# A change to a kernel

A Trainium2 kernel in raw Bass. Each change is traced through the code before it is run; then its result is given, and at the end why.

## The inputs

From the reference program:

~~~python
kernel_name = 'mk_rec_standalone_d1_rec_r8_8d88cc'
_drawn_inputs = setup_inputs
def setup_inputs(seed: int=0):
    np.random.seed(seed)
    _w = jnp.asarray
    def _rec_inputs():
        import jax
        import jax.numpy as jnp
        _rk = jax.random.key(seed)
        r_x = -0.000125008 + 0.999885 * jax.random.normal(jax.random.fold_in(_rk, 1), (2048, 32, 64), jnp.float32)
        return r_x
    r_x = _rec_inputs()
    def _L0_rec_setup():
        import jax, jax.numpy as jnp
        import numpy as np
        B, N_FEAT, D = (2048, 32, 64)
        HID1, HID2, HOF = (1024, 512, 64)
        OUT = 1
        N_PAIRS = N_FEAT * (N_FEAT - 1) // 2
        EPS = 1e-05
        def _batchnorm(h, g, beta):
            m = jnp.mean(h, axis=0)
            v = jnp.var(h, axis=0)
            return g * (h - m) * jax.lax.rsqrt(v + EPS) + beta
        _IU, _JU = np.triu_indices(N_FEAT, k=1)
        key = jax.random.key(seed)
        ks = jax.random.split(key, 16)
        s = 0.02
        return {'x': jax.random.normal(ks[0], (B, N_FEAT, D), dtype=jnp.float32), 'W1': jax.random.normal(ks[1], (N_FEAT * D, HID1), dtype=jnp.float32) * s, 'b1': jnp.zeros((HID1,), jnp.float32), 'g1': jnp.ones((HID1,), jnp.float32), 'beta1': jnp.zeros((HID1,), jnp.float32), 'W2': jax.random.normal(ks[2], (HID1, HID2), dtype=jnp.float32) * s, 'b2': jnp.zeros((HID2,), jnp.float32), 'g2': jnp.ones((HID2,), jnp.float32), 'beta2': jnp.zeros((HID2,), jnp.float32), 'W3': jax.random.normal(ks[3], (HID2, HOF), dtype=jnp.float32) * s, 'b3': jnp.zeros((HOF,), jnp.float32), 'Wc': jax.random.normal(ks[4], (HOF + N_PAIRS, OUT), dtype=jnp.float32) * s, 'bc': jnp.zeros((OUT,), jnp.float32)}
    _L0_rec_all = _L0_rec_setup()
    _L0_rec_in = {k: v for k, v in _L0_rec_all.items() if k in ('W1', 'b1', 'g1', 'beta1', 'W2', 'b2', 'g2', 'beta2', 'W3', 'b3', 'Wc', 'bc')}
    del _L0_rec_all
    return {'r_x': r_x, 'L0_rec_W1': _L0_rec_in['W1'], 'L0_rec_b1': _L0_rec_in['b1'], 'L0_rec_g1': _L0_rec_in['g1'], 'L0_rec_beta1': _L0_rec_in['beta1'], 'L0_rec_W2': _L0_rec_in['W2'], 'L0_rec_b2': _L0_rec_in['b2'], 'L0_rec_g2': _L0_rec_in['g2'], 'L0_rec_beta2': _L0_rec_in['beta2'], 'L0_rec_W3': _L0_rec_in['W3'], 'L0_rec_b3': _L0_rec_in['b3'], 'L0_rec_Wc': _L0_rec_in['Wc'], 'L0_rec_bc': _L0_rec_in['bc']}
def setup_inputs(seed=0):
    import zlib
    import numpy as np
    out = dict(_drawn_inputs(seed))
    spreads = {'L0_rec_b1': (0.0, 2.0),
     'L0_rec_g1': (1.0, 0.6),
     'L0_rec_beta1': (0.0, 2.0),
     'L0_rec_b2': (0.0, 2.0),
     'L0_rec_g2': (1.0, 0.6),
     'L0_rec_beta2': (0.0, 0.8),
     'L0_rec_b3': (0.0, 2.0)}
    factors = {'L0_rec_W1': 2.777, 'L0_rec_W2': 2.77, 'L0_rec_W3': 2.716}
    for name, (base, spread) in spreads.items():
        noise = np.random.default_rng([zlib.crc32(name.encode()), seed]).standard_normal(out[name].shape)
        drawn = base * np.exp(spread * noise) if base else spread * noise
        out[name] = jnp.asarray(drawn.astype(out[name].dtype))
    for name, factor in factors.items():
        out[name] = (out[name] * factor).astype(out[name].dtype)
    return out
~~~

## The kernel

This version passes the check below.

~~~python
import concourse.bass as bass
from concourse import mybir
from contextlib import ExitStack
FP32 = mybir.dt.float32
FP32R = mybir.dt.float32r
ALU = mybir.AluOpType
ACT = mybir.ActivationFunctionType
AX = mybir.AxisListType
P = 128
B, NF, D = 2048, 32, 64
F = NF * D
H1, H2, HO = 1024, 512, 64
EPS = 1e-5
NT = 512
TILES = B // NT
KT = F // P
DK = P // NF
HALF = H1 // 2
MT = HALF // P
K2 = H1 // P
M2 = H2 // P
XT_SLOTS = 8
HL_SLOTS = 4
W_STAGE = 4
BLKS = NT // 32
COLS = B // P
LAG = 5
def build(nc, x, W1, b1, g1, beta1, W2, b2, g2, beta2, W3, b3, Wc, bc, out):
    ctx = ExitStack()
    with ctx:
        def sb(name, shape, dt=FP32):
            return ctx.enter_context(nc.sbuf_tensor(name, shape, dt))
        def sem(name):
            return ctx.enter_context(nc.semaphore(name))
        w_hl = sb("w_hl", [P, KT, 2, HALF], FP32R)
        x_hl = sb("x_hl", [P, HL_SLOTS, 2, NT], FP32R)
        xT = sb("xT", [P, XT_SLOTS, NT])
        x_raw = sb("x_raw", [P, BLKS, NT])
        h1 = sb("h1", [P, K2, TILES, NT])
        w_raw = sb("w_raw", [P, W_STAGE, HALF])
        h2 = x_raw[:, :, :].rearrange("p (m n) c -> p m n c", m=M2)
        pair_sum = h1[:, K2 - 1, :, :]
        pair_prod = h1[:, K2 - 2, :, :]
        ident = sb("ident", [P, P])
        ones = sb("ones", [P, P])
        c_raw = sb("c_raw", [P, NF])
        c_mask = sb("c_mask", [P, DK])
        c_full = sb("c_full", [P, NF, DK])
        c_hl = sb("c_hl", [P, 2, P], FP32R)
        NPAR = 3 * K2 + 3 * M2
        par_rows = sb("par_rows", [NPAR, P])
        par = sb("par", [P, NPAR])
        b1_c, g1_c, be1_c = (par[:, i * K2:(i + 1) * K2] for i in range(3))
        b2_c, g2_c, be2_c = (par[:, 3 * K2 + i * M2:3 * K2 + (i + 1) * M2] for i in range(3))
        w3 = sb("w3", [P, M2, HO])
        w3p = sb("w3p", [P, HO])
        wc_b = sb("wc_b", [P, HO])
        b3_b = sb("b3_b", [P, HO])
        bc_b = sb("bc_b", [P, 1])
        w3c = sb("w3c", [P, M2])
        k3 = sb("k3", [P, 1])
        kc = sb("kc", [P, 1])
        st1 = sb("st1", [P, K2, TILES, 6])
        st2 = sb("st2", [P, M2, TILES, 6])
        mv1 = sb("mv1", [P, K2, 2])
        mv2 = sb("mv2", [P, M2, 2])
        ve = sb("ve", [P, K2])
        sd = sb("sd", [P, K2])
        r0 = sb("r0", [P, K2])
        nt = sb("nt", [P, K2])
        a1 = sb("a1", [P, K2])
        c1 = sb("c1", [P, K2])
        b2f = sb("b2f", [P, M2])
        a2 = sb("a2", [P, M2])
        v2 = sb("v2", [P, M2])
        s2 = sb("s2", [P, M2])
        s2s = sb("s2s", [P, 1])
        y_pair = sb("y_pair", [P, COLS])
        y_sb = sb("y_sb", [P, COLS])
        ps = [ctx.enter_context(nc.psum_tensor(f"ps{i}", [P, NT], FP32)) for i in range(8)]
        ps_y, ps_m = ps[6], ps[7]
        ps_par = ps_m[:, 0:NPAR]
        ps_b2 = ps_m[:, 64:64 + M2]
        ps_k = ps_m[:, 96:97]
        x_loaded = sem("x_loaded")
        w_loaded = [sem(f"w_loaded{i}") for i in range(W_STAGE)]
        w2b_loaded = sem("w2b_loaded")
        c_loaded = sem("c_loaded")
        par_loaded = sem("par_loaded")
        l3_loaded = sem("l3_loaded")
        y_stored = sem("y_stored")
        pool_set = sem("pool_set")
        par_turned = sem("par_turned")
        par_ready = sem("par_ready")
        c_split = sem("c_split")
        c_built = sem("c_built")
        turned = sem("turned")
        x_hi = sem("x_hi")
        x_lo = sem("x_lo")
        w_hi = sem("w_hi")
        w_lo = sem("w_lo")
        pe_steps = sem("pe_steps")
        m_done = sem("m_done")
        prod_done = sem("prod_done")
        sum_done = sem("sum_done")
        h1_ready = sem("h1_ready")
        st1_done = sem("st1_done")
        yp_done = sem("yp_done")
        yp_saved = sem("yp_saved")
        ve_ready = sem("ve_ready")
        sd_ready = sem("sd_ready")
        a1_ready = sem("a1_ready")
        w2_hi = sem("w2_hi")
        w2_lo = sem("w2_lo")
        h_hi = sem("h_hi")
        h_lo = sem("h_lo")
        pe_steps2 = sem("pe_steps2")
        b2_done = sem("b2_done")
        b2_ready = sem("b2_ready")
        m2_done = sem("m2_done")
        h2_ready = sem("h2_ready")
        v2_ready = sem("v2_ready")
        s2_ready = sem("s2_ready")
        y_done = sem("y_done")
        y_ready = sem("y_ready")
        dve_chain = sem("dve_chain")
        x_v = x.rearrange("(g j c) i d -> c g j (i d)", g=4, j=32)
        w1_v = W1.rearrange("(i t e) n -> t i e n", t=KT, e=DK)
        steps = TILES * KT
        VE = [K2 // 2, K2 // 2, M2 - 1, 1]
        block = ctx.enter_context(nc.Block())
        @block.sync
        def _(sp):
            def load_x(n):
                for q in range(4):
                    for cc in range(4):
                        src = x_v[n * 4 + cc, :, :, q * NT:(q + 1) * NT].rearrange("g j f -> j g f")
                        sp.dma_start(x_raw[32 * q:32 * q + 32, 4 * cc:4 * cc + 4, :], src).then_inc(x_loaded, 16)
            def load_w1(s, k):
                if s or k >= W_STAGE:
                    sp.wait_ge(w_hi, s * KT + k - W_STAGE + 1)
                    sp.wait_ge(w_lo, s * KT + k - W_STAGE + 1)
                sp.dma_start(w_raw[:, k % W_STAGE, :],
                             w1_v[k, :, :, s * HALF:(s + 1) * HALF]).then_inc(w_loaded[k % W_STAGE], 16)
            for s in range(2):
                if s:
                    sp.wait_ge(turned, steps)
                load_x(0)
                for k in range(KT):
                    load_w1(s, k)
                with sp.Fori(1, TILES) as n:
                    sp.wait_ge(turned, n * KT + s * steps)
                    load_x(n)
            for k in range(K2 // 2):
                sp.wait_ge(w_hi, KT + KT - W_STAGE + k + 1)
                sp.wait_ge(w_lo, KT + KT - W_STAGE + k + 1)
                sp.dma_start(w_raw[:, k, :], W2[k * P:(k + 1) * P, :]).then_inc(w_loaded[k], 16)
            sp.wait_ge(x_hi, 2 * steps)
            sp.wait_ge(x_lo, 2 * steps)
            sp.dma_start(xT[:, 0:K2 // 2, :],
                         W2[H1 // 2:H1, :].rearrange("(k p) n -> p k n", p=P)).then_inc(w2b_loaded, 16)
            sp.wait_ge(y_ready, 1)
            sp.dma_start(out.rearrange("(p c) o -> p (c o)", c=COLS), y_sb[:, :]).then_inc(y_stored, 16)
            sp.wait_ge(y_stored, 16)
        @block.gpsimd
        def _(pool):
            pool.memset(c_raw[:, :], 0.0).then_inc(pool_set, 1)
            pool.memset(ident[:, :], 0.0).then_inc(pool_set, 1)
            pool.memset(ones[:, :], 1.0).then_inc(pool_set, 1)
            pool.wait_ge(pool_set, 3)
            pool.affine_select(out=ident[:, :], in_=ident[:, :], compare_op=ALU.not_equal, fill=1.0, base=0,
                               pattern=[[-1, P]], channel_multiplier=1).then_inc(pool_set, 1)
            for s in range(2):
                for k in range(KT):
                    pool.wait_ge(w_loaded[k % W_STAGE], 16 * (s * KT // W_STAGE + k // W_STAGE + 1))
                    pool.wait_ge(w_hi, s * KT + k + 1)
                    if s:
                        pool.wait_ge(pe_steps, steps - KT + k + 1)
                    pool.tensor_tensor(w_hl[:, k, 1, :], w_raw[:, k % W_STAGE, :],
                                       w_hl[:, k, 0, :].bitcast(FP32), ALU.subtract).then_inc(w_lo, 1)
        @block.scalar
        def _(act):
            act.wait_ge(pool_set, 3)
            for i in range(NF - 1):
                at = HO + i * (2 * NF - i - 1) // 2
                src = Wc[at:at + NF - 1 - i, :].rearrange("a o -> o a").to_broadcast([DK, NF - 1 - i])
                act.dma_start(c_raw[DK * i:DK * i + DK, i + 1:NF], src).then_inc(c_loaded, 16)
            for i, v in enumerate((b1, g1, beta1)):
                act.dma_start(par_rows[i * K2:(i + 1) * K2, :],
                              v.rearrange("(m p) -> m p", p=P)).then_inc(par_loaded, 16)
            for i, v in enumerate((b2, g2, beta2)):
                act.dma_start(par_rows[3 * K2 + i * M2:3 * K2 + (i + 1) * M2, :],
                              v.rearrange("(m p) -> m p", p=P)).then_inc(par_loaded, 16)
            act.dma_start(w3[:, :, :], W3.rearrange("(m p) h -> p m h", p=P)).then_inc(l3_loaded, 16)
            act.dma_start(wc_b[:, :], Wc[0:HO, :].rearrange("a o -> o a").to_broadcast([P, HO])).then_inc(l3_loaded, 16)
            act.dma_start(b3_b[:, :], b3.rearrange("(o a) -> o a", o=1).to_broadcast([P, HO])).then_inc(l3_loaded, 16)
            act.dma_start(bc_b[:, :], bc.rearrange("(o a) -> o a", o=1).to_broadcast([P, 1])).then_inc(l3_loaded, 16)
            act.wait_ge(c_built, 1)
            act.copy(c_hl[:, 0, :], c_full[:, :, :].rearrange("p j e -> p (j e)")).then_inc(c_split, 1)
            def hi_of_w1(s, k):
                act.wait_ge(w_loaded[k % W_STAGE], 16 * (s * KT // W_STAGE + k // W_STAGE + 1))
                if s:
                    act.wait_ge(pe_steps, steps - KT + k + 1)
                act.copy(w_hl[:, k, 0, :], w_raw[:, k % W_STAGE, :]).then_inc(w_hi, 1)
            def hi_of_x(u, k, first):
                act.wait_ge(turned, u * KT + k + 1)
                if not (first and k < HL_SLOTS):
                    act.wait_ge(pe_steps, u * KT + k - HL_SLOTS + 1)
                act.copy(x_hl[:, k % HL_SLOTS, 0, :], xT[:, k % XT_SLOTS, :]).then_inc(x_hi, 1)
            def relu1(s, u, n):
                for m in range(MT):
                    if m < MT - 1:
                        act.wait_ge(m_done, (u - 1) * (MT - 1) + m + 1)
                    else:
                        act.wait_ge(pe_steps, u * KT)
                    act.activation(h1[:, s * MT + m, n, :], ps[m][:, :], ACT.Relu,
                                   bias=b1_c[:, s * MT + m:s * MT + m + 1]).then_inc(h1_ready, 1)
            for s in range(2):
                for k in range(KT):
                    if s and k == HL_SLOTS - 1:
                        relu1(0, TILES, TILES - 1)
                    hi_of_w1(s, k)
                    hi_of_x(s * TILES, k, s == 0)
                with act.Fori(1, TILES) as n:
                    u = n + s * TILES
                    for k in range(KT):
                        if k == HL_SLOTS - 1:
                            if s == 0:
                                act.wait_ge(par_ready, 1)
                            else:
                                act.wait_ge(yp_saved, 1)
                            relu1(s, u, n - 1)
                        hi_of_x(u, k, False)
            def root(n):
                act.wait_ge(ve_ready, n + 1)
                act.activation(sd[:, 0:VE[n]], ve[:, 0:VE[n]], ACT.Sqrt).then_inc(sd_ready, 1)
            def hi_of_w2(k):
                act.wait_ge(a1_ready, 1 + k // (K2 // 2))
                if k < K2 // 2:
                    act.wait_ge(w_loaded[k], 16 * (2 * KT // W_STAGE + 1))
                    act.wait_ge(pe_steps, 2 * steps - KT + K2)
                    src = w_raw[:, k, :]
                else:
                    act.wait_ge(w2b_loaded, 16)
                    src = xT[:, k - K2 // 2, :]
                act.activation(w_hl[:, k, 0, :], src, ACT.Copy, scale=a1[:, k:k + 1]).then_inc(w2_hi, 1)
            def hi_of_h1(n, k, first):
                if first:
                    act.wait_ge(pe_steps, 2 * steps - KT + K2 + k + 1)
                    if k >= K2 // 2:
                        act.wait_ge(h1_ready, 2 * TILES * MT)
                else:
                    act.wait_ge(pe_steps2, (n - 1) * K2 + k + 1)
                act.copy(w_hl[:, K2 + k, 0, :], h1[:, k, n, :]).then_inc(h_hi, 1)
            def relu2(n):
                for m in range(M2):
                    if m < M2 - 1:
                        act.wait_ge(m2_done, n * (M2 - 1) + m + 1)
                    else:
                        act.wait_ge(pe_steps2, (n + 1) * K2)
                    act.activation(h2[:, m, n, :], ps[m][:, :], ACT.Relu, bias=b2f[:, m:m + 1]).then_inc(h2_ready, 1)
            root(0)
            for k in range(K2 // 2):
                hi_of_w2(k)
            for k in range(K2 // 2):
                hi_of_h1(0, k, True)
            relu1(1, 2 * TILES, TILES - 1)
            for k in range(K2 // 2, K2):
                hi_of_h1(0, k, True)
            root(1)
            for k in range(K2 // 2, K2):
                hi_of_w2(k)
            act.wait_ge(b2_ready, 1)
            with act.Fori(1, TILES) as n:
                for k in range(K2):
                    if k == K2 - 1:
                        relu2(n - 1)
                    hi_of_h1(n, k, False)
            for m in range(M2):
                act.wait_ge(m2_done, (TILES - 1) * (M2 - 1) + m + 1)
                act.activation(h2[:, m, TILES - 1, :], ps[m][:, :], ACT.Relu, bias=b2f[:, m:m + 1]).then_inc(h2_ready, 1)
                if m >= M2 - 2:
                    root(m - M2 + 4)
        @block.tensor
        def _(pe):
            pe.wait_ge(pool_set, 4)
            pe.wait_ge(par_loaded, 96)
            pe.transpose(ps_par, par_rows[:, :], ident[0:NPAR, 0:NPAR]).then_inc(par_turned, 1)
            def three(acc, w_hi_ap, w_lo_ap, x_hi_ap, x_lo_ap, start, stop):
                pe.matmul(acc, w_hi_ap, x_hi_ap, start=start, stop=False)
                pe.matmul(acc, w_hi_ap, x_lo_ap, start=False, stop=False)
                return pe.matmul(acc, w_lo_ap, x_hi_ap, start=False, stop=stop)
            def step1(s, u, k, first_in_sweep):
                hi, lo = x_hl[:, k % HL_SLOTS, 0, :], x_hl[:, k % HL_SLOTS, 1, :]
                pe.wait_ge(x_hi, u * KT + k + 1)
                pe.wait_ge(x_lo, u * KT + k + 1)
                if first_in_sweep:
                    pe.wait_ge(w_hi, s * KT + k + 1)
                    pe.wait_ge(w_lo, s * KT + k + 1)
                for m in range(MT):
                    if k == 0 and not (s == 0 and first_in_sweep):
                        pe.wait_ge(h1_ready, (u - 1) * MT + m + 1)
                    cols = slice(m * P, (m + 1) * P)
                    mm = three(ps[m][:, :], w_hl[:, k, 0, cols], w_hl[:, k, 1, cols], hi, lo, k == 0, k == KT - 1)
                    if k == KT - 1 and m < MT - 1:
                        mm.then_inc(m_done, 1)
                if s == 0:
                    if first_in_sweep and k == 0:
                        pe.wait_ge(c_split, 2)
                    if not (first_in_sweep and k < 2):
                        pe.wait_ge(prod_done, u * KT + k - 1)
                    mm = three(ps[4 + k % 2][:, :], c_hl[:, 0, :], c_hl[:, 1, :], hi, lo, True, True)
                mm.then_inc(pe_steps, 1)
            for s in range(2):
                for k in range(KT):
                    step1(s, s * TILES, k, True)
                    if s and k == 7:
                        pe.wait_ge(sum_done, TILES * (KT - 1))
                        for c in range(COLS):
                            mm = pe.matmul(ps_y[:, c:c + 1], pair_sum[:, c // 4, (c % 4) * P:(c % 4 + 1) * P],
                                           ones[:, 0:1], start=True, stop=True)
                        mm.then_inc(yp_done, 1)
                with pe.Fori(1, TILES) as n:
                    for k in range(KT):
                        step1(s, n + s * TILES, k, False)
            def step2(n, k, first, m_from=0, m_to=M2):
                pe.wait_ge(h_hi, n * K2 + k + 1)
                pe.wait_ge(h_lo, n * K2 + k + 1)
                if first:
                    pe.wait_ge(w2_hi, k + 1)
                    pe.wait_ge(w2_lo, k + 1)
                for m in range(m_from, m_to):
                    if k == 0:
                        if first:
                            pe.wait_ge(h1_ready, (2 * TILES - 1) * MT + m + 1)
                        else:
                            pe.wait_ge(h2_ready, (n - 1) * M2 + m + 1)
                    cols = slice(m * P, (m + 1) * P)
                    mm = three(ps[m][:, :], w_hl[:, k, 0, cols], w_hl[:, k, 1, cols],
                               w_hl[:, K2 + k, 0, :], w_hl[:, K2 + k, 1, :], k == 0, k == K2 - 1)
                    if k == K2 - 1 and (m < M2 - 1 or m_from):
                        mm.then_inc(m2_done, 1)
                    elif m == M2 - 1 and not m_from:
                        mm.then_inc(pe_steps2, 1)
            for k in range(K2):
                step2(0, k, True)
                if k == K2 // 2:
                    pe.wait_ge(a1_ready, 2)
                    for m in range(M2):
                        for kk in range(K2):
                            w = w_raw[:, kk, m * P:(m + 1) * P] if kk < K2 // 2 else \
                                xT[:, kk - K2 // 2, m * P:(m + 1) * P]
                            mm = pe.matmul(ps_b2[:, m:m + 1], w, c1[:, kk:kk + 1], start=(kk == 0), stop=(kk == K2 - 1))
                    mm.then_inc(b2_done, 1)
            with pe.Fori(1, TILES - 1) as n:
                for k in range(K2):
                    step2(n, k, False)
            for m in range(M2):
                for k in range(K2):
                    step2(TILES - 1, k, False, m, m + 1)
            pe.wait_ge(yp_saved, 1)
            for m in range(M2):
                pe.wait_ge(v2_ready, 1 if m < M2 - 1 else 2)
                for c in range(COLS):
                    mm = pe.matmul(ps_y[:, c:c + 1], h2[:, m, c // 4, (c % 4) * P:(c % 4 + 1) * P], v2[:, m:m + 1],
                                   start=(m == 0 and c == 0), stop=(m == M2 - 1), skip_group_check=True)
            mm.then_inc(y_done, 1)
            pe.wait_ge(s2_ready, 1)
            pe.matmul(ps_k, ones[:, :], s2s[:, :], start=True, stop=True).then_inc(y_done, 1)
        @block.vector
        def _(dve):
            chain = [0]
            def link(ins):
                chain[0] += 1
                ins.then_inc(dve_chain, 1)
                dve.wait_ge(dve_chain, chain[0])
            dve.wait_ge(pool_set, 4)
            link(dve.tensor_reduce(c_mask[:, :], ident[:, :].rearrange("p (i e) -> p e i", e=DK), AX.X, ALU.max))
            dve.wait_ge(c_loaded, 16 * (NF - 1))
            for e in range(DK):
                last = dve.tensor_scalar(c_full[:, :, e], c_raw[:, :], c_mask[:, e:e + 1], None, ALU.mult)
            last.then_inc(c_built, 1)
            dve.wait_ge(c_split, 1)
            dve.tensor_tensor(c_hl[:, 1, :], c_full[:, :, :].rearrange("p j e -> p (j e)"),
                              c_hl[:, 0, :].bitcast(FP32), ALU.subtract).then_inc(c_split, 1)
            def turn(u, k, first):
                if k == 0:
                    dve.wait_ge(x_loaded, (u + 1) * 256)
                if not (first and k < XT_SLOTS):
                    dve.wait_ge(x_hi, u * KT + k - XT_SLOTS + 1)
                dve.transpose(xT[:, k % XT_SLOTS, :],
                              x_raw[:, :, :].rearrange("p b (i d) -> p b i d", d=D)[:, :, :, DK * k:DK * k + DK]
                              ).then_inc(turned, 1)
            def lo_of_x(u, k, first):
                dve.wait_ge(x_hi, u * KT + k + 1)
                if not (first and k < HL_SLOTS):
                    dve.wait_ge(pe_steps, u * KT + k - HL_SLOTS + 1)
                dve.tensor_tensor(x_hl[:, k % HL_SLOTS, 1, :], xT[:, k % XT_SLOTS, :],
                                  x_hl[:, k % HL_SLOTS, 0, :].bitcast(FP32), ALU.subtract).then_inc(x_lo, 1)
            def product(n, k):
                dve.wait_ge(pe_steps, n * KT + k + 1)
                dst = pair_sum[:, n, :] if k == 0 else pair_prod[:, k % 4, :]
                dve.tensor_tensor(dst, ps[4 + k % 2][:, :], xT[:, k % XT_SLOTS, :], ALU.mult).then_inc(prod_done, 1)
            def add_up(n, k):
                dve.wait_ge(prod_done, n * KT + k + 1)
                if k >= 2:
                    dve.wait_ge(sum_done, n * (KT - 1) + k - 1)
                dve.tensor_tensor(pair_sum[:, n, :], pair_sum[:, n, :], pair_prod[:, k % 4, :],
                                  ALU.add).then_inc(sum_done, 1)
            def stats1(s, u, n, m):
                dve.wait_ge(h1_ready, (u - 1) * MT + m + 1)
                dve.bn_stats(st1[:, s * MT + m, n, :], h1[:, s * MT + m, n, :]).then_inc(st1_done, 1)
            def steps_of(s, u, n, first, pairs_before, pairs_now):
                for k in range(KT):
                    turn(u, k, first and s == 0)
                    if k >= 1:
                        lo_of_x(u, k - 1, first and s == 0)
                    elif not (first and s == 0):
                        lo_of_x(u - 1, KT - 1, False)
                    if k < LAG and pairs_before:
                        product(n - 1, KT + k - LAG)
                    if k <= LAG and pairs_before:
                        add_up(n - 1, KT + k - LAG - 1)
                    if k >= LAG and pairs_now:
                        product(n, k - LAG)
                    if k >= LAG + 2 and pairs_now:
                        add_up(n, k - LAG - 1)
                    if not (first and s == 0) and HL_SLOTS + 1 <= k < HL_SLOTS + 1 + MT:
                        if first:
                            stats1(s - 1, u, TILES - 1, k - HL_SLOTS - 1)
                        else:
                            stats1(s, u, n - 1, k - HL_SLOTS - 1)
            def fold_scale(g, be, mv, a, c, lo, hi, batch):
                w = hi - lo
                dve.tensor_scalar(ve[:, 0:w], mv[:, lo:hi, 1], EPS, None, ALU.add).then_inc(ve_ready, 1)
                dve.wait_ge(sd_ready, batch + 1)
                link(dve.reciprocal(r0[:, 0:w], sd[:, 0:w]))
                link(dve.tensor_tensor(nt[:, 0:w], r0[:, 0:w], r0[:, 0:w], ALU.mult))
                link(dve.tensor_tensor(nt[:, 0:w], nt[:, 0:w], ve[:, 0:w], ALU.mult))
                link(dve.tensor_scalar(nt[:, 0:w], nt[:, 0:w], -0.5, 1.5, ALU.mult, ALU.add))
                link(dve.tensor_tensor(nt[:, 0:w], nt[:, 0:w], r0[:, 0:w], ALU.mult))
                link(dve.tensor_tensor(a[:, lo:hi], nt[:, 0:w], g[:, lo:hi], ALU.mult))
                link(dve.tensor_tensor(nt[:, 0:w], mv[:, lo:hi, 0], a[:, lo:hi], ALU.mult))
                return dve.tensor_tensor(c[:, lo:hi], be[:, lo:hi], nt[:, 0:w], ALU.subtract)
            def lo_of_w2(k):
                dve.wait_ge(w2_hi, k + 1)
                src = w_raw[:, k, :] if k < K2 // 2 else xT[:, k - K2 // 2, :]
                dve.scalar_tensor_tensor(w_hl[:, k, 1, :], src, a1[:, k:k + 1], w_hl[:, k, 0, :].bitcast(FP32),
                                         ALU.mult, ALU.subtract).then_inc(w2_lo, 1)
            def lo_of_h1(n, k):
                dve.wait_ge(h_hi, n * K2 + k + 1)
                dve.tensor_tensor(w_hl[:, K2 + k, 1, :], h1[:, k, n, :], w_hl[:, K2 + k, 0, :].bitcast(FP32),
                                  ALU.subtract).then_inc(h_lo, 1)
            for s in range(2):
                steps_of(s, s * TILES, TILES if s else 0, True, s == 1, s == 0)
                if s == 0:
                    dve.wait_ge(par_turned, 1)
                    dve.tensor_copy(par[:, :], ps_par).then_inc(par_ready, 1)
                    dve.wait_ge(l3_loaded, 64)
                    for m in range(M2):
                        link(dve.tensor_tensor(w3p[:, :], w3[:, m, :], wc_b[:, :], ALU.mult))
                        link(dve.tensor_reduce(w3c[:, m:m + 1], w3p[:, :], AX.X, ALU.add))
                    link(dve.tensor_tensor(w3p[:, :], b3_b[:, :], wc_b[:, :], ALU.mult))
                    link(dve.tensor_reduce(k3[:, :], w3p[:, :], AX.X, ALU.add))
                    link(dve.tensor_tensor(k3[:, :], k3[:, :], bc_b[:, :], ALU.add))
                else:
                    dve.wait_ge(yp_done, 1)
                    dve.tensor_copy(y_pair[:, :], ps_y[:, 0:COLS]).then_inc(yp_saved, 1)
                with dve.Fori(1, TILES) as n:
                    steps_of(s, n + s * TILES, n, False, s == 0, s == 0)
            lo_of_x(2 * TILES - 1, KT - 1, False)
            dve.wait_ge(st1_done, TILES * MT)
            for m in range(MT):
                link(dve.bn_aggr(mv1[:, m, :], st1[:, m, :, :].rearrange("p t s -> p (t s)")))
            fold_scale(g1_c, be1_c, mv1, a1, c1, 0, MT, 0).then_inc(a1_ready, 1)
            for k in range(K2 // 2):
                lo_of_w2(k)
            for k in range(K2 // 2):
                lo_of_h1(0, k)
            for m in range(MT):
                stats1(1, 2 * TILES, TILES - 1, m)
            dve.wait_ge(st1_done, 2 * TILES * MT)
            for m in range(MT, K2):
                link(dve.bn_aggr(mv1[:, m, :], st1[:, m, :, :].rearrange("p t s -> p (t s)")))
            fold_scale(g1_c, be1_c, mv1, a1, c1, MT, K2, 1).then_inc(a1_ready, 1)
            for k in range(K2 // 2, K2):
                lo_of_w2(k)
                lo_of_h1(0, k)
            dve.wait_ge(b2_done, 1)
            dve.tensor_tensor(b2f[:, :], ps_b2, b2_c, ALU.add).then_inc(b2_ready, 1)
            def stats2(n, m):
                dve.wait_ge(h2_ready, n * M2 + m + 1)
                return dve.bn_stats(st2[:, m, n, :], h2[:, m, n, :])
            with dve.Fori(1, TILES) as n:
                for k in range(K2 - 1):
                    lo_of_h1(n, k)
                for m in range(M2):
                    stats2(n - 1, m)
                lo_of_h1(n, K2 - 1)
            def norm2(lo, hi, batch):
                for m in range(lo, hi):
                    link(stats2(TILES - 1, m))
                    link(dve.bn_aggr(mv2[:, m, :], st2[:, m, :, :].rearrange("p t s -> p (t s)")))
                link(fold_scale(g2_c, be2_c, mv2, a2, s2, lo, hi, batch))
                dve.tensor_tensor(v2[:, lo:hi], a2[:, lo:hi], w3c[:, lo:hi], ALU.mult).then_inc(v2_ready, 1)
                link(dve.tensor_tensor(s2[:, lo:hi], s2[:, lo:hi], w3c[:, lo:hi], ALU.mult))
            norm2(0, M2 - 1, 2)
            norm2(M2 - 1, M2, 3)
            dve.tensor_reduce(s2s[:, :], s2[:, :], AX.X, ALU.add).then_inc(s2_ready, 1)
            dve.wait_ge(y_done, 2)
            link(dve.tensor_tensor(kc[:, :], k3[:, :], ps_k, ALU.add))
            dve.scalar_tensor_tensor(y_sb[:, :], ps_y[:, 0:COLS], kc[:, 0:1], y_pair[:, :], ALU.add,
                                     ALU.add).then_inc(y_ready, 1)
_INS = ['r_x', 'L0_rec_W1', 'L0_rec_b1', 'L0_rec_g1', 'L0_rec_beta1', 'L0_rec_W2', 'L0_rec_b2', 'L0_rec_g2',
        'L0_rec_beta2', 'L0_rec_W3', 'L0_rec_b3', 'L0_rec_Wc', 'L0_rec_bc']
_OUTS = [((B, 1), 'float32')]
def kernel(**inputs):
    import numpy as _np
    import concourse.bacc as _bacc
    from concourse import mybir as _mybir
    from concourse.bass_utils import run_bass_kernel_spmd as _run
    nc = _bacc.Bacc("TRN2", target_bir_lowering=False, num_devices=1)
    arrays, args = {}, []
    for name in _INS:
        a = _np.ascontiguousarray(inputs[name])
        arrays[f"in_{name}_dram"] = a
        args.append(nc.dram_tensor(f"in_{name}_dram", a.shape, _mybir.dt.from_np(a.dtype), kind="ExternalInput").ap())
    for i, (shape, dtype) in enumerate(_OUTS):
        dt = _mybir.dt.from_np(_np.dtype(dtype))
        args.append(nc.dram_tensor(f"out_{i}_dram", shape, dt, kind="ExternalOutput").ap())
    build(nc, *args)
    r = _run(nc, [arrays], core_ids=[0])
    got = tuple(r.results[0][f"out_{i}_dram"] for i in range(len(_OUTS)))
    return got[0]
~~~

## The check

Each version is built for the chip and then run in the instruction-level simulator with its race detector on. The run must end, and the outputs must be finite and agree with the reference within bounds. A version can fail by a data race, a semaphore race, a deadlock, NaN or inf, wrong values, a read of memory that it has not written, or a refusal by the build. The simulator fills memory that was never written with NaN and refuses most reads of bytes that still belong to an earlier tile.

## Change 1, to the kernel above

~~~diff
--- before.py
+++ after.py
@@ -24,7 +24,8 @@
 W_STAGE = 4
 BLKS = NT // 32
 COLS = B // P
-LAG = 5
+LAG = HL_SLOTS
+TURNED_EARLY = KT // 2
 def build(nc, x, W1, b1, g1, beta1, W2, b2, g2, beta2, W3, b3, Wc, bc, out):
     ctx = ExitStack()
     with ctx:
@@ -38,8 +39,8 @@
         x_raw = sb("x_raw", [P, BLKS, NT])
         h1 = sb("h1", [P, K2, TILES, NT])
         w_raw = sb("w_raw", [P, W_STAGE, HALF])
-        h2 = x_raw[:, :, :].rearrange("p (m n) c -> p m n c", m=M2)
-        pair_sum = h1[:, K2 - 1, :, :]
+        h2 = x_raw[:, :, :].rearrange("p (m t) (q n j) -> p m (t q) n j", m=M2, n=TILES, j=32)
+        pair_sum = h1[:, K2 - 1, :, :].rearrange("p t (q n j) -> p (t q) n j", n=TILES, j=32)
         pair_prod = h1[:, K2 - 2, :, :]
         ident = sb("ident", [P, P])
         ones = sb("ones", [P, P])
@@ -124,18 +125,26 @@
         y_done = sem("y_done")
         y_ready = sem("y_ready")
         dve_chain = sem("dve_chain")
-        x_v = x.rearrange("(g j c) i d -> c g j (i d)", g=4, j=32)
+        x_v = x.rearrange("(n j g) i d -> n j g (i d)", n=TILES, j=32)
         w1_v = W1.rearrange("(i t e) n -> t i e n", t=KT, e=DK)
         steps = TILES * KT
         VE = [K2 // 2, K2 // 2, M2 - 1, 1]
+        def turned_slot(s, k):
+            if s == 0 and k >= XT_SLOTS:
+                return h1[:, MT + (k - XT_SLOTS) // TILES, (k - XT_SLOTS) % TILES, :]
+            return xT[:, k % XT_SLOTS, :]
+        def load_x(eng, n, quarters):
+            for q in quarters:
+                eng.dma_start(x_raw[32 * q:32 * q + 32, :, :],
+                              x_v[n, :, :, q * NT:(q + 1) * NT]).then_inc(x_loaded, 16)
+        def reload_x(eng, u, n, quarters):
+            eng.wait_ge(turned, u * KT)
+            load_x(eng, n, quarters)
+        def by_rows(tile):
+            return tile.rearrange("p (g j) -> p g j", j=32)
         block = ctx.enter_context(nc.Block())
         @block.sync
         def _(sp):
-            def load_x(n):
-                for q in range(4):
-                    for cc in range(4):
-                        src = x_v[n * 4 + cc, :, :, q * NT:(q + 1) * NT].rearrange("g j f -> j g f")
-                        sp.dma_start(x_raw[32 * q:32 * q + 32, 4 * cc:4 * cc + 4, :], src).then_inc(x_loaded, 16)
             def load_w1(s, k):
                 if s or k >= W_STAGE:
                     sp.wait_ge(w_hi, s * KT + k - W_STAGE + 1)
@@ -143,14 +152,16 @@
                 sp.dma_start(w_raw[:, k % W_STAGE, :],
                              w1_v[k, :, :, s * HALF:(s + 1) * HALF]).then_inc(w_loaded[k % W_STAGE], 16)
             for s in range(2):
-                if s:
-                    sp.wait_ge(turned, steps)
-                load_x(0)
+                if s == 0:
+                    load_x(sp, 0, (0, 1))
                 for k in range(KT):
                     load_w1(s, k)
-                with sp.Fori(1, TILES) as n:
-                    sp.wait_ge(turned, n * KT + s * steps)
-                    load_x(n)
+                    if k == TURNED_EARLY + W_STAGE:
+                        reload_x(sp, s * TILES + 1, 1, (0, 1))
+                with sp.Fori(2, TILES) as n:
+                    reload_x(sp, n + s * TILES, n, (0, 1))
+                if s == 0:
+                    reload_x(sp, TILES, 0, (0, 1))
             for k in range(K2 // 2):
                 sp.wait_ge(w_hi, KT + KT - W_STAGE + k + 1)
                 sp.wait_ge(w_lo, KT + KT - W_STAGE + k + 1)
@@ -180,7 +191,8 @@
                                        w_hl[:, k, 0, :].bitcast(FP32), ALU.subtract).then_inc(w_lo, 1)
         @block.scalar
         def _(act):
-            act.wait_ge(pool_set, 3)
+            load_x(act, 0, (2, 3))
+            act.wait_ge(pool_set, 1)
             for i in range(NF - 1):
                 at = HO + i * (2 * NF - i - 1) // 2
                 src = Wc[at:at + NF - 1 - i, :].rearrange("a o -> o a").to_broadcast([DK, NF - 1 - i])
@@ -195,18 +207,18 @@
             act.dma_start(wc_b[:, :], Wc[0:HO, :].rearrange("a o -> o a").to_broadcast([P, HO])).then_inc(l3_loaded, 16)
             act.dma_start(b3_b[:, :], b3.rearrange("(o a) -> o a", o=1).to_broadcast([P, HO])).then_inc(l3_loaded, 16)
             act.dma_start(bc_b[:, :], bc.rearrange("(o a) -> o a", o=1).to_broadcast([P, 1])).then_inc(l3_loaded, 16)
-            act.wait_ge(c_built, 1)
-            act.copy(c_hl[:, 0, :], c_full[:, :, :].rearrange("p j e -> p (j e)")).then_inc(c_split, 1)
             def hi_of_w1(s, k):
                 act.wait_ge(w_loaded[k % W_STAGE], 16 * (s * KT // W_STAGE + k // W_STAGE + 1))
                 if s:
                     act.wait_ge(pe_steps, steps - KT + k + 1)
                 act.copy(w_hl[:, k, 0, :], w_raw[:, k % W_STAGE, :]).then_inc(w_hi, 1)
-            def hi_of_x(u, k, first):
+            def hi_of_x(s, u, k, n_next, first=False):
                 act.wait_ge(turned, u * KT + k + 1)
                 if not (first and k < HL_SLOTS):
                     act.wait_ge(pe_steps, u * KT + k - HL_SLOTS + 1)
-                act.copy(x_hl[:, k % HL_SLOTS, 0, :], xT[:, k % XT_SLOTS, :]).then_inc(x_hi, 1)
+                act.copy(x_hl[:, k % HL_SLOTS, 0, :], turned_slot(s, k)).then_inc(x_hi, 1)
+                if k == TURNED_EARLY + 1 and n_next is not None:
+                    reload_x(act, u + 1, n_next, (2, 3))
             def relu1(s, u, n):
                 for m in range(MT):
                     if m < MT - 1:
@@ -215,22 +227,27 @@
                         act.wait_ge(pe_steps, u * KT)
                     act.activation(h1[:, s * MT + m, n, :], ps[m][:, :], ACT.Relu,
                                    bias=b1_c[:, s * MT + m:s * MT + m + 1]).then_inc(h1_ready, 1)
+            def tile1(s, u, n, n_next):
+                for k in range(KT):
+                    if k == HL_SLOTS - 1:
+                        relu1(s, u, n - 1)
+                    hi_of_x(s, u, k, n_next)
             for s in range(2):
                 for k in range(KT):
                     if s and k == HL_SLOTS - 1:
                         relu1(0, TILES, TILES - 1)
                     hi_of_w1(s, k)
-                    hi_of_x(s * TILES, k, s == 0)
-                with act.Fori(1, TILES) as n:
-                    u = n + s * TILES
-                    for k in range(KT):
-                        if k == HL_SLOTS - 1:
-                            if s == 0:
-                                act.wait_ge(par_ready, 1)
-                            else:
-                                act.wait_ge(yp_saved, 1)
-                            relu1(s, u, n - 1)
-                        hi_of_x(u, k, False)
+                    if s == 0 and k == 0:
+                        act.wait_ge(c_built, 1)
+                        act.copy(c_hl[:, 0, :], c_full[:, :, :].rearrange("p j e -> p (j e)")).then_inc(c_split, 1)
+                    hi_of_x(s, s * TILES, k, 1, first=(s == 0))
+                if s == 0:
+                    act.wait_ge(par_ready, 1)
+                else:
+                    act.wait_ge(yp_saved, 1)
+                with act.Fori(1, TILES - 1) as n:
+                    tile1(s, n + s * TILES, n, n + 1)
+                tile1(s, (s + 1) * TILES - 1, TILES - 1, None if s else 0)
             def root(n):
                 act.wait_ge(ve_ready, n + 1)
                 act.activation(sd[:, 0:VE[n]], ve[:, 0:VE[n]], ACT.Sqrt).then_inc(sd_ready, 1)
@@ -258,7 +275,7 @@
                         act.wait_ge(m2_done, n * (M2 - 1) + m + 1)
                     else:
                         act.wait_ge(pe_steps2, (n + 1) * K2)
-                    act.activation(h2[:, m, n, :], ps[m][:, :], ACT.Relu, bias=b2f[:, m:m + 1]).then_inc(h2_ready, 1)
+                    act.activation(h2[:, m, :, n, :], by_rows(ps[m][:, :]), ACT.Relu, bias=b2f[:, m:m + 1]).then_inc(h2_ready, 1)
             root(0)
             for k in range(K2 // 2):
                 hi_of_w2(k)
@@ -278,7 +295,7 @@
                     hi_of_h1(n, k, False)
             for m in range(M2):
                 act.wait_ge(m2_done, (TILES - 1) * (M2 - 1) + m + 1)
-                act.activation(h2[:, m, TILES - 1, :], ps[m][:, :], ACT.Relu, bias=b2f[:, m:m + 1]).then_inc(h2_ready, 1)
+                act.activation(h2[:, m, :, TILES - 1, :], by_rows(ps[m][:, :]), ACT.Relu, bias=b2f[:, m:m + 1]).then_inc(h2_ready, 1)
                 if m >= M2 - 2:
                     root(m - M2 + 4)
         @block.tensor
@@ -317,7 +334,7 @@
                     if s and k == 7:
                         pe.wait_ge(sum_done, TILES * (KT - 1))
                         for c in range(COLS):
-                            mm = pe.matmul(ps_y[:, c:c + 1], pair_sum[:, c // 4, (c % 4) * P:(c % 4 + 1) * P],
+                            mm = pe.matmul(ps_y[:, c:c + 1], pair_sum[:, c, :, :].rearrange("p n j -> p (n j)"),
                                            ones[:, 0:1], start=True, stop=True)
                         mm.then_inc(yp_done, 1)
                 with pe.Fori(1, TILES) as n:
@@ -362,7 +379,7 @@
             for m in range(M2):
                 pe.wait_ge(v2_ready, 1 if m < M2 - 1 else 2)
                 for c in range(COLS):
-                    mm = pe.matmul(ps_y[:, c:c + 1], h2[:, m, c // 4, (c % 4) * P:(c % 4 + 1) * P], v2[:, m:m + 1],
+                    mm = pe.matmul(ps_y[:, c:c + 1], h2[:, m, c, :, :].rearrange("p n j -> p (n j)"), v2[:, m:m + 1],
                                    start=(m == 0 and c == 0), stop=(m == M2 - 1), skip_group_check=True)
             mm.then_inc(y_done, 1)
             pe.wait_ge(s2_ready, 1)
@@ -374,62 +391,65 @@
                 chain[0] += 1
                 ins.then_inc(dve_chain, 1)
                 dve.wait_ge(dve_chain, chain[0])
-            dve.wait_ge(pool_set, 4)
-            link(dve.tensor_reduce(c_mask[:, :], ident[:, :].rearrange("p (i e) -> p e i", e=DK), AX.X, ALU.max))
-            dve.wait_ge(c_loaded, 16 * (NF - 1))
-            for e in range(DK):
-                last = dve.tensor_scalar(c_full[:, :, e], c_raw[:, :], c_mask[:, e:e + 1], None, ALU.mult)
-            last.then_inc(c_built, 1)
-            dve.wait_ge(c_split, 1)
-            dve.tensor_tensor(c_hl[:, 1, :], c_full[:, :, :].rearrange("p j e -> p (j e)"),
-                              c_hl[:, 0, :].bitcast(FP32), ALU.subtract).then_inc(c_split, 1)
-            def turn(u, k, first):
+            def build_c():
+                dve.wait_ge(pool_set, 4)
+                link(dve.tensor_reduce(c_mask[:, :], ident[:, :].rearrange("p (i e) -> p e i", e=DK), AX.X, ALU.max))
+                dve.wait_ge(c_loaded, 16 * (NF - 1))
+                for e in range(DK):
+                    last = dve.tensor_scalar(c_full[:, :, e], c_raw[:, :], c_mask[:, e:e + 1], None, ALU.mult)
+                last.then_inc(c_built, 1)
+                dve.wait_ge(c_split, 1)
+                dve.tensor_tensor(c_hl[:, 1, :], c_full[:, :, :].rearrange("p j e -> p (j e)"),
+                                  c_hl[:, 0, :].bitcast(FP32), ALU.subtract).then_inc(c_split, 1)
+            def turn(s, u, k):
                 if k == 0:
-                    dve.wait_ge(x_loaded, (u + 1) * 256)
-                if not (first and k < XT_SLOTS):
-                    dve.wait_ge(x_hi, u * KT + k - XT_SLOTS + 1)
-                dve.transpose(xT[:, k % XT_SLOTS, :],
+                    dve.wait_ge(x_loaded, (u + 1) * 64)
+                dve.transpose(turned_slot(s, k),
                               x_raw[:, :, :].rearrange("p b (i d) -> p b i d", d=D)[:, :, :, DK * k:DK * k + DK]
                               ).then_inc(turned, 1)
-            def lo_of_x(u, k, first):
+            def lo_of_x(s, u, k, first=False):
                 dve.wait_ge(x_hi, u * KT + k + 1)
                 if not (first and k < HL_SLOTS):
                     dve.wait_ge(pe_steps, u * KT + k - HL_SLOTS + 1)
-                dve.tensor_tensor(x_hl[:, k % HL_SLOTS, 1, :], xT[:, k % XT_SLOTS, :],
+                dve.tensor_tensor(x_hl[:, k % HL_SLOTS, 1, :], turned_slot(s, k),
                                   x_hl[:, k % HL_SLOTS, 0, :].bitcast(FP32), ALU.subtract).then_inc(x_lo, 1)
             def product(n, k):
                 dve.wait_ge(pe_steps, n * KT + k + 1)
-                dst = pair_sum[:, n, :] if k == 0 else pair_prod[:, k % 4, :]
-                dve.tensor_tensor(dst, ps[4 + k % 2][:, :], xT[:, k % XT_SLOTS, :], ALU.mult).then_inc(prod_done, 1)
+                dst = pair_sum[:, :, n, :] if k == 0 else by_rows(pair_prod[:, k % 4, :])
+                dve.tensor_tensor(dst, by_rows(ps[4 + k % 2][:, :]), by_rows(turned_slot(0, k)),
+                                  ALU.mult).then_inc(prod_done, 1)
             def add_up(n, k):
                 dve.wait_ge(prod_done, n * KT + k + 1)
                 if k >= 2:
                     dve.wait_ge(sum_done, n * (KT - 1) + k - 1)
-                dve.tensor_tensor(pair_sum[:, n, :], pair_sum[:, n, :], pair_prod[:, k % 4, :],
+                dve.tensor_tensor(pair_sum[:, :, n, :], pair_sum[:, :, n, :], by_rows(pair_prod[:, k % 4, :]),
                                   ALU.add).then_inc(sum_done, 1)
             def stats1(s, u, n, m):
                 dve.wait_ge(h1_ready, (u - 1) * MT + m + 1)
                 dve.bn_stats(st1[:, s * MT + m, n, :], h1[:, s * MT + m, n, :]).then_inc(st1_done, 1)
-            def steps_of(s, u, n, first, pairs_before, pairs_now):
+            def steps_of(s, u, n, first=False, last=False):
                 for k in range(KT):
-                    turn(u, k, first and s == 0)
-                    if k >= 1:
-                        lo_of_x(u, k - 1, first and s == 0)
-                    elif not (first and s == 0):
-                        lo_of_x(u - 1, KT - 1, False)
-                    if k < LAG and pairs_before:
+                    if k < LAG and (s == 0 and not first or s == 1 and first):
                         product(n - 1, KT + k - LAG)
-                    if k <= LAG and pairs_before:
+                    elif k >= LAG and s == 0:
+                        product(n, k - LAG)
+                    lo_of_x(s, u, k, first and s == 0)
+                    for kk in (2 * k + 1, 2 * k + 2):
+                        if kk < KT:
+                            turn(s, u, kk)
+                    if k == KT - 1 and not last:
+                        turn(s, u + 1, 0)
+                    if k <= LAG and (s == 0 and not first or s == 1 and first):
                         add_up(n - 1, KT + k - LAG - 1)
-                    if k >= LAG and pairs_now:
-                        product(n, k - LAG)
-                    if k >= LAG + 2 and pairs_now:
+                    elif k >= LAG + 2 and s == 0:
                         add_up(n, k - LAG - 1)
-                    if not (first and s == 0) and HL_SLOTS + 1 <= k < HL_SLOTS + 1 + MT:
-                        if first:
-                            stats1(s - 1, u, TILES - 1, k - HL_SLOTS - 1)
-                        else:
-                            stats1(s, u, n - 1, k - HL_SLOTS - 1)
+                    if HL_SLOTS <= k < HL_SLOTS + MT:
+                        if not first:
+                            stats1(s, u, n - 1, k - HL_SLOTS)
+                        elif s:
+                            stats1(s - 1, u, TILES - 1, k - HL_SLOTS)
+                    if first and s == 0 and k == 0:
+                        build_c()
             def fold_scale(g, be, mv, a, c, lo, hi, batch):
                 w = hi - lo
                 dve.tensor_scalar(ve[:, 0:w], mv[:, lo:hi, 1], EPS, None, ALU.add).then_inc(ve_ready, 1)
@@ -452,7 +472,9 @@
                 dve.tensor_tensor(w_hl[:, K2 + k, 1, :], h1[:, k, n, :], w_hl[:, K2 + k, 0, :].bitcast(FP32),
                                   ALU.subtract).then_inc(h_lo, 1)
             for s in range(2):
-                steps_of(s, s * TILES, TILES if s else 0, True, s == 1, s == 0)
+                if s == 0:
+                    turn(0, 0, 0)
+                steps_of(s, s * TILES, s * TILES, first=True)
                 if s == 0:
                     dve.wait_ge(par_turned, 1)
                     dve.tensor_copy(par[:, :], ps_par).then_inc(par_ready, 1)
@@ -466,9 +488,9 @@
                 else:
                     dve.wait_ge(yp_done, 1)
                     dve.tensor_copy(y_pair[:, :], ps_y[:, 0:COLS]).then_inc(yp_saved, 1)
-                with dve.Fori(1, TILES) as n:
-                    steps_of(s, n + s * TILES, n, False, s == 0, s == 0)
-            lo_of_x(2 * TILES - 1, KT - 1, False)
+                with dve.Fori(1, TILES - s) as n:
+                    steps_of(s, n + s * TILES, n)
+            steps_of(1, 2 * TILES - 1, TILES - 1, last=True)
             dve.wait_ge(st1_done, TILES * MT)
             for m in range(MT):
                 link(dve.bn_aggr(mv1[:, m, :], st1[:, m, :, :].rearrange("p t s -> p (t s)")))
@@ -490,7 +512,7 @@
             dve.tensor_tensor(b2f[:, :], ps_b2, b2_c, ALU.add).then_inc(b2_ready, 1)
             def stats2(n, m):
                 dve.wait_ge(h2_ready, n * M2 + m + 1)
-                return dve.bn_stats(st2[:, m, n, :], h2[:, m, n, :])
+                return dve.bn_stats(st2[:, m, n, :], h2[:, m, :, n, :])
             with dve.Fori(1, TILES) as n:
                 for k in range(K2 - 1):
                     lo_of_h1(n, k)
~~~

### Trace

1. The hunks, in order.
 - Constants: `LAG` 5 becomes 4; `TURNED_EARLY` is 8.
 - `h2` (over `x_raw`) and `pair_sum` (over `h1[7]`) get a 16 x 4 x 32 column view.
 - `x_v` is regrouped. `turned_slot` puts sweep 0's k >= 8 in `h1[4..5]`. `reload_x` and `by_rows` are new.
 - sync: loads quarters 0 and 1 and reloads at k == 12, `Fori(2, TILES)` and once between sweeps.
 - scalar: loads quarters 2 and 3; `pool_set` wait 3 becomes 1; the `c_built` wait and `c_hl` hi copy move into s = 0, k = 0; `tile1`; one tile is peeled.
 - scalar `relu2`: writes through the `h2` view.
 - tensor: the `pair_sum` and `h2` operands are re-viewed.
 - vector: `build_c` is a function called inside `steps_of`; `turn` loses its `x_hi` wait and waits 64 per tile; `lo_of_x`, `product`, `add_up` and `stats1` are rescheduled; `stats2` reads a strided view.

2. Views. `x_raw` is [P,16,512]. For `(m t)(q n j)`, t steps 512 and q steps 128 with count 4, so `(t q)` is one step of 128 and count 16. In `pair_sum[:, c, :, :]`, n steps 32 over 32 contiguous j, so `p (n j)` is 128 contiguous words. The row in `x_v` is n*512 + j*16 + g. A 32x32 block transpose puts block g in columns 32g..32g+31, so `by_rows` gives [g, j]. Column c of `ps_y` has partition n*32+j, and `out` has row p*16+c = n*512 + j*16 + c. The mapping agrees. `bn_stats` takes a 16 x 32 strided input; the Trainium skill does not say how it treats two free dims, so a small doubt stays about the build.

3. `x_loaded`. Does a mixed count from two queues let a turn start early? Each tile has 2 DMAs from sync and 2 from scalar, 64 in all. `reload_x` waits `turned >= u*KT`, and those turns followed `x_loaded >= u*64`, so every earlier DMA has fully counted before the next tile's issue. The Trainium skill's DMA page warns that two DMAs sharing a semaphore can fill each other's count. Here the wait needs the full total of all issued DMAs, so that case does not arise.

4. Reload coverage. Sync issues tile 0, then u = 1 (at k = 12), 2, 3, 4, then u = 5 (at k = 12), 6, 7. Scalar issues tile 0, then at k == 9 of tiles 0..6 reloads u = 1..7, and the last tile passes None. Both cover 8 tiles. At u = 1 the wait is `turned >= 16`. Vector turns 2k+1 and 2k+2 at step k, so turn 15 is at step 7, which needs only `x_hi >= 8` and `pe_steps >= 4`. Once the pipeline runs, these waits close.

5. Slots without the `x_hi` wait in `turn`. In sweep 1, kk overwrites kk-8. After `lo_of_x(k)` all hi copies through k are done; the case needs 2k+2-8 <= k, true for k <= 6, and at k = 7 kk = 15 displaces 7. Each displaced slot has been read. In sweep 0 there are 16 separate slots. Slot 12 is rewritten at step 5 of the next tile, while `product(n-1, 12)` ran at its step 0. `h1[4..5]` is first written by `relu1(1, 5, 0)`, after `yp_saved`, which follows the last products. Closed.

6. Products at LAG 4. PE step k waits `prod_done >= u*KT + k - 1`, so it needs product k-2, issued at vector step k+2. That product waits only for PE step k-2, and `lo_of_x(k+1)` before it needs `pe_steps` k-2. At the sweep edge, PE's last step of u = 3 waits 62, met by product 13 at step 1 of u = 4, which needs `x_hi >= 65` from step 0; scalar's copy for that needs `pe_steps >= 61`, PE step 12. No cycle. `relu1` at k == 3 and `stats1` from step 4 also line up.

7. `pool_set >= 1` before the `c_raw` DMAs. The first increment is the `c_raw` memset, all from one Pool queue, which the Trainium skill calls strict FIFO. The DMAs write only `c_raw`. No sign of trouble.

8. The moved coefficient build. Who reaches `c_built` first? Scalar, at s = 0, k = 0, runs:
 - `hi_of_w1(0, 0)`: `w_loaded[0] >= 16`, then copy, `w_hi` = 1.
 - `act.wait_ge(c_built, 1)`.
 - the copy to `c_hl`, `c_split` = 1.
 - only then `hi_of_x(...)`, whose copy ends in `.then_inc(x_hi, 1)`.
 
 Hence `x_hi` stays 0 until `c_built` is 1.

9. Vector's side. First `turn(0, 0, 0)`: waits `x_loaded >= 64`, sets `turned` to 1. Then `steps_of(0, 0, 0, first=True)` at k = 0:
 - the product branches: k < LAG but `s == 0 and not first` is false; k >= LAG is false. Nothing.
 - `lo_of_x(s, u, k, first and s == 0)`: its first line is `dve.wait_ge(x_hi, u * KT + k + 1)`, which is `x_hi >= 1`. The `first` flag skips only the `pe_steps` wait.
 - the turns of kk = 1 and 2.
 - last in the body, `if first and s == 0 and k == 0: build_c()`, which holds the only `.then_inc(c_built, 1)`.

10. Is there another source of either count? `x_hi` is incremented only in `hi_of_x` on scalar, and its first call is the one behind the `c_built` wait. `c_built` is incremented only in `build_c`, with one call. Vector blocks at `x_hi >= 1` with `c_built` = 0; scalar blocks at `c_built >= 1` with `x_hi` = 0. Each engine follows its own stream in order, so neither passes. In the version before, `build_c`'s body preceded all steps on vector and the hi copy preceded all of scalar's loop, so the cycle was absent.

11. The other engines then stop. PE, after the `par` transpose, waits `x_hi >= 1`. Gpsimd finishes `w_lo` = 1 and waits `w_hi >= 2`. Sync has issued w1 k = 0..4 and waits `w_hi >= 2` for k = 5. None touches the cycle.

12. Ranking. The wait cycle of steps 8 to 10 holds on every schedule, at the very first x step. No race or wrong value comes earlier: before the block only loads, memsets, one turn, one weight copy and its subtract, and the parameter transpose run, each with its wait. The one thing that could precede it is a build objection to the two-dim `bn_stats` input, for which nothing printed speaks. The forecast is a deadlock between scalar and vector, `c_built` against `x_hi`.

Verdict before the run: it deadlocks (chance of passing: 2 in 100).

### Result

The version deadlocked.

~~~text
DeadlockException: Deadlock detected!
simulate(): machine quiescent with 19 timeline(s) still parked — deadlock:
  core 0 I-1212: parked on SemWait { wait: SyncWait { sync_type: semaphore, id: 116, ant_name: Some("x_hi"), wait_mode: sem_ge_imm, wait_value: Some(1), wait_reg: None }, receive_overhead_ns: 12 }
  core 0 I-225: parked on SemWait { wait: SyncWait { sync_type: semaphore, id: 118, ant_name: Some("w_hi"), wait_mode: sem_ge_imm, wait_value: Some(2), wait_reg: None }, receive_overhead_ns: 35 }
  core 0 I-2994: parked on SemWait { wait: SyncWait { sync_type: semaphore, id: 116, ant_name: Some("x_hi"), wait_mode: sem_ge_imm, wait_value: Some(1), wait_reg: None }, receive_overhead_ns: 7 }
  core 0 I-381: parked on SemWait { wait: SyncWait { sync_type: semaphore, id: 114, ant_name: Some("c_built"), wait_mode: sem_ge_imm, wait_value: Some(1), wait_reg: None }, receive_overhead_ns: 8 }
[cut]
~~~

## Trying a fix

Steps 8 to 10 found this fault: I-381 is parked on `c_built` >= 1, and I-1212 and I-2994 on `x_hi` >= 1. A repair must let one count rise first; placing scalar's coefficient copy after `hi_of_x` keeps vector's early turns.

~~~diff
--- before.py
+++ after.py
@@ -238,8 +238,8 @@
                         relu1(0, TILES, TILES - 1)
                     hi_of_w1(s, k)
+                    hi_of_x(s, s * TILES, k, 1, first=(s == 0))
                     if s == 0 and k == 0:
                         act.wait_ge(c_built, 1)
                         act.copy(c_hl[:, 0, :], c_full[:, :, :].rearrange("p j e -> p (j e)")).then_inc(c_split, 1)
-                    hi_of_x(s, s * TILES, k, 1, first=(s == 0))
                 if s == 0:
                     act.wait_ge(par_ready, 1)
~~~

The first `hi_of_x` needs only `turned` >= 1, so `x_hi` reaches 1, vector passes `lo_of_x` and runs `build_c`; scalar then copies and `c_split` reaches 2 before PE's first coefficient matmul. No count changes. The remaining risk is a fault hidden behind the early stop: the strided `bn_stats` input, the slots in `h1` or the reload order. The waits traced for these close, so a pass is likely. Chance of passing: 89 in 100.

The patched version failed with a data race.

~~~text
RaceCondition: Single-core race (core 0)
WRITE(xT) without proper synchronization with prior op READ(xT) which is DVE instruction #295, but this WRITE is only synchronized with DVE instructions through #294.
Prior Instruction I-3504 : DVE TensorTensor wait:S[pe_steps]>=65 out=[dt.float32r@x_hl_set+512:[[4096, 128], [1, 512]]] in=[dt.float32@xT_set+2048:[[4096, 128], [1, 512]], dt.float32@x_hl_set:[[4096, 128], [1, 512]]] op=AluOpType.subtract  update:S[x_lo]++1
Current Instruction I-3516 : DVE StreamTranspose out=[dt.float32@xT_set+2048:[[4096, 128], [1, 512]]] in=[dt.float32@x_raw_set+48:[[8192, 128], [64, 128], [1, 4]]]  update:S[turned]++1
~~~

### A second try, on top of the first

The first fault is gone: the run reaches sweep 1, where another fault that it hid shows. I-3504, waiting `pe_steps` >= 65, is `lo_of_x(1, 4, 4)`, reading `xT` slot 4. I-3516 reads `x_raw` from 48, so it is `turn(1, 4, 12)` at step 5, writing slot 4. The `x_hi` wait in `lo_of_x` proves scalar's copy but not this read, and its `pe_steps` >= 66 proves PE only through step 1. The last `add_up` wait covers step 3. Program order alone separates read #295 from the write, so step 5 of the trace closed this too soon. The change set it off by turning two slots per step. Later turns and tiles 5 to 7 share the gap. `turn` in sweep 1 must wait for the displaced slot's `x_lo` count.

~~~diff
--- before.py
+++ after.py
@@ -405,4 +405,6 @@
                 if k == 0:
                     dve.wait_ge(x_loaded, (u + 1) * 64)
+                if s == 1:
+                    dve.wait_ge(x_lo, u * KT + k - XT_SLOTS + 1)
                 dve.transpose(turned_slot(s, k),
                               x_raw[:, :, :].rearrange("p b (i d) -> p b i d", d=D)[:, :, :, DK * k:DK * k + DK]
~~~

Turn k displaces step k - 8, whose `x_lo` increment makes the count `u * KT + k - 7`, so the read is finished before the write. That `lo_of_x` always stands earlier in vector's stream, since 2k + 2 - 8 <= k for every k up to 6 and turn 15 displaces 7; no deadlock follows. Sweep 0's slots are guarded by the product and sum waits. The part not yet run, mainly layer 2 with strided `bn_stats`, keeps some risk. Chance of passing: 86 in 100.

The patched version passed the check.

The pass confirms both hunks together; the first was also run alone, in the first try, the second never without the first, and the patched version was not run on a chip. The fault that the first try left open was not among the three places it listed as remaining risk; it lay in the slots of `xT`. The patch cures both faults. For turns 0 to 7 the new wait adds nothing: the `pe_steps` wait in `lo_of_x` already covers their slots' readers. Turns 14 and 15 now wait for the completion of `lo_of_x` 6 and 7. In the second try, "Turn k displaces step k - 8" does not hold for turns 0 to 7 of tile 4: sweep 0 keeps its steps 8 to 15 in `h1`, so these turns displace step k of tile 3, whose reads lie earlier still.

## Why change 1 failed

The rule for the cycle comes from the code: each engine runs its own stream in order. The kernel before built the coefficients ahead of every x step on both engines. A chip would hang too, since both waits are unsatisfiable by program order; the Trainium skill's debugging page names such waits as a cause of hangs.

The second fault's rule comes from the run: a write on vector over bytes that an earlier vector instruction read needs a wait or an explicit drain that implies that read's completion. The race detector reported the missing order; the run does not show that a chip would compute wrong values without it. Before the change, `turn(u, k)` displaced step k - 8, and `lo_of_x(u, k - 2)`, issued one step earlier, had waited for `pe_steps` through PE step k - 6, which implies that read.

The trace in hindsight. Steps 8 to 10 decided the first result, and the cause is the reported one.

Step 5 is false in "Each displaced slot has been read": in sweep 1 some of the reads by `lo_of_x` were issued, not known complete. The run after the first try reported this as a race, and the pass with the `x_lo` wait in `turn` bears it out. Its "kk overwrites kk-8" is also false for turns 0 to 7 of tile 4, which overwrite step kk of tile 3; this did not cause the race.

Step 12 is false in "only loads, memsets, one turn": gpsimd also runs `affine_select` on `ident`.

The pass of the patched version settles step 2's doubt for the build and simulator: the strided `bn_stats` input is accepted.

To carry over. When a one-time setup exchange between two engines is moved into their main loops, write down for the first trip the order of waits and increments on both sides, and check that the two sides' first increments do not each stand behind a wait for the other's; one of them may, as `c_built` stands behind `x_hi` in the repair. When a buffer's refill is moved earlier, find for each slot the wait that proves its last read complete, on the same engine too.
